# A change to a kernel

A Trainium2 kernel in Tile for eight cores. Each change is traced through the code before it is run; then its result is given, and at the end why.

## The inputs

From the reference program:

~~~python
kernel_name = 'mk_adaln_d1_jaxref_r8_e971c3'
~~~

The reference program's inputs, by name, type and shape, before any split over the cores:

~~~text
L0_attn_x: bfloat16 [1, 2048, 256]
L0_attn_w_qa: bfloat16 [256, 96]
L0_attn_q_a_norm_w: bfloat16 [96]
L0_attn_w_qb: bfloat16 [96, 3072]
L0_attn_w_kva: bfloat16 [256, 128]
L0_attn_kv_a_norm_w: bfloat16 [64]
L0_attn_w_kvb: bfloat16 [64, 4096]
L0_attn_w_o: bfloat16 [2048, 256]
L0_ffn_w_gate: bfloat16 [256, 8]
L0_ffn_wi_0: bfloat16 [8, 256, 128]
L0_ffn_wi_1: bfloat16 [8, 256, 128]
L0_ffn_wo: bfloat16 [8, 128, 256]
L0_c: bfloat16 [1, 256]
L0_wmod: bfloat16 [256, 1536]
~~~

## The kernel

This version passes the check below.

~~~python
from itertools import islice
import numpy as np
import ml_dtypes
import concourse.bass as bass
from concourse import mybir
BF = mybir.dt.bfloat16
F32 = mybir.dt.float32
ALU = mybir.AluOpType
ACTF = mybir.ActivationFunctionType
GROUPS = [list(range(8))]
S, D, H, NB = 2048, 256, 16, 16
QL, KL, DN, DR = 96, 64, 128, 64
SCALE = 1.0 / np.sqrt(192.0)
def input_shard_spec():
    ax = ("core_a", "core_b", "hbm")
    return {
        "L0_attn_w_qb": (None, ax),
        "L0_attn_w_kvb": (None, ax),
        "L0_attn_w_o": (ax, None),
    }
def _tables():
    inv = (1.0 / (10000.0 ** (np.arange(0, DR, 2, dtype=np.float32) / DR))).astype(np.float32)
    fr = np.outer(np.arange(S, dtype=np.float32), inv)
    emb = np.concatenate((fr, fr), -1)
    cos, sin = np.cos(emb), np.sin(emb)
    tok = np.concatenate((cos, sin), -1).reshape(2, 8, 8, 16, 128)
    tok = tok.transpose(2, 1, 3, 0, 4).reshape(8, 128, 2, 128)
    tra = np.stack((cos.T, sin.T), 1).reshape(DR, 2, 4, 512).transpose(2, 0, 1, 3)
    tra = np.concatenate((tra, tra), 1)
    con = np.zeros((128, 11, 128), np.float32)
    con[:, 0] = np.eye(128)
    con[:, 1] = np.triu(np.ones((128, 128)))
    con[:, 2] = -1e30 * np.tril(np.ones((128, 128)), -1)
    for e in range(8):
        con[e, 3 + e, :] = 1.0
    b = ml_dtypes.bfloat16
    return tok.astype(b), tra.astype(b), con.astype(b)
def kernel(tc, ins, outs):
    nc = tc.nc
    out = outs[0][0]
    x = ins["L0_attn_x"][0]
    tok_np, tra_np, con_np = _tables()
    tok_d = nc.inline_tensor(tok_np, name="tok_tab")
    tra_d = nc.inline_tensor(tra_np, name="tra_tab")
    con_d = nc.inline_tensor(con_np, name="con_tab")
    with tc.sbuf_pool(name="w", bufs=1) as wp, tc.sbuf_pool(name="a", bufs=2) as ap_, \
            tc.psum_pool(name="ps", bufs=1) as pp:
        def wt(shape, dt=BF, name=None):
            return wp.tile(shape, dt, name=name)
        def mm_ps(shape, dt=F32):
            return pp.tile(shape, dt, name="mm", tag="mm", bufs=2)
        pid = nc.sync.partition_id()
        xv = x.rearrange("(b r p) d -> r b p d", r=8, p=16)
        idt = wt([128, 3, 128], name="idt")
        esel = wt([128, 8, 128], name="esel")
        xt = [wt([128, D], name=f"xt{j}") for j in range(2)]
        cs = wt([128, 2, 128], name="cs")
        cT = wt([128, 2], name="cT")
        wmA = wt([128, 2, 512], name="wmA")
        wmB = wt([128, 2, 1024], name="wmB")
        wcat = wt([128, 2, 288], name="wcat")
        wqb = wt([QL, 384], name="wqb")
        wkvb = wt([KL, 512], name="wkvb")
        wo_a = wt([128, 2, 256], name="wo_a")
        wqn_b = wt([QL, 1], name="wqn_b")
        wkn_b = wt([KL, 1], name="wkn_b")
        wqn = wt([QL, 1], F32, name="wqn")
        wkn = wt([128, 1], F32, name="wkn")
        tra = [wt([128, 2, 512], name=f"tra{j}") for j in range(4)]
        wg = wt([128, 2, 8], name="wg")
        wi0 = [wt([128, 8, 128], name=f"wi0{k}") for k in range(2)]
        wi1 = [wt([128, 8, 128], name=f"wi1{k}") for k in range(2)]
        wo = wt([128, 8, 256], name="wo")
        wm = ins["L0_wmod"][:, :].rearrange("(k p) n -> p k n", p=128)
        nc.scalar.dma_start(out=cT[:], in_=ins["L0_c"][0].rearrange("(k p) -> p k", p=128))
        nc.scalar.dma_start(out=wmA[:], in_=wm[:, :, 0:512])
        nc.sync.dma_start(out=xt[0][:], in_=xv[bass.ds(pid, 1), 0:8])
        nc.sync.dma_start(out=idt[:], in_=con_d[:, 0:3, :])
        nc.sync.dma_start(out=wcat[:, :, 96:224], in_=ins["L0_attn_w_kva"][:, :].rearrange("(k p) n -> p k n", p=128))
        nc.sync.dma_start(out=wcat[:, :, 0:96], in_=ins["L0_attn_w_qa"][:, :].rearrange("(k p) n -> p k n", p=128))
        nc.sync.dma_start(out=xt[1][:], in_=xv[bass.ds(pid, 1), 8:16])
        nc.sync.dma_start(out=cs[:], in_=tok_d[bass.ds(pid, 1)].rearrange("o p j d -> (o p) j d"))
        nc.gpsimd.dma_start(out=wqn_b[:], in_=ins["L0_attn_q_a_norm_w"][:].rearrange("(p o) -> p o", o=1))
        nc.gpsimd.dma_start(out=wkn_b[:], in_=ins["L0_attn_kv_a_norm_w"][:].rearrange("(p o) -> p o", o=1))
        nc.sync.dma_start(out=wqb[:], in_=ins["L0_attn_w_qb"][:, :])
        nc.sync.dma_start(out=wkvb[:], in_=ins["L0_attn_w_kvb"][:, :])
        nc.sync.dma_start(out=tra[0][:], in_=tra_d[0])
        nc.sync.dma_start(out=tra[1][:], in_=tra_d[1])
        nc.sync.dma_start(out=wmB[:], in_=wm[:, :, 512:1536])
        nc.sync.dma_start(out=wo_a[:], in_=ins["L0_attn_w_o"][:, :].rearrange("(h p) n -> p h n", p=128))
        def after(dma, dep):
            tc.add_manual_dep(dma.ins, dep.ins.name,
                              mybir.DependencyInfo(mybir.DependencyClass.Sync, mybir.DependencyReason.DATA),
                              reason="bulk load after the gather's operands")
        bulk = [
            (tra[2][:], tra_d[2]),
            (wo[:], ins["L0_ffn_wo"][:, :, :].rearrange("e p n -> p e n")),
            (tra[3][:], tra_d[3]),
            (wg[:], ins["L0_ffn_w_gate"][:, :].rearrange("(k p) n -> p k n", p=128)),
            (wi0[0][:], ins["L0_ffn_wi_0"][:, 0:128, :].rearrange("e p m -> p e m")),
            (wi0[1][:], ins["L0_ffn_wi_0"][:, 128:256, :].rearrange("e p m -> p e m")),
            (wi1[0][:], ins["L0_ffn_wi_1"][:, 0:128, :].rearrange("e p m -> p e m")),
            (wi1[1][:], ins["L0_ffn_wi_1"][:, 128:256, :].rearrange("e p m -> p e m")),
            (esel[:], con_d[:, 3:11, :]),
        ]
        def load_after(dep):
            if bulk:
                dst, src = bulk.pop(0)
                after(nc.sync.dma_start(out=dst, in_=src), dep)
        ident = idt[:, 0]
        tri = idt[:, 1]
        nhalf = wt([128, 2], F32, name="nhalf")
        nc.gpsimd.memset(nhalf[:], -0.5)
        th = wt([128, 2], F32, name="th")
        sc2 = wt([128, 2], F32, name="sc2")
        sc = wt([128, 2], name="sc")
        def silu_c():
            nc.scalar.activation(out=th[:], in_=cT[:], func=ACTF.Tanh, scale=0.5)
            nc.vector.scalar_tensor_tensor(out=sc2[:], in0=th[:], scalar=1.0, in1=cT[:], op0=ALU.add, op1=ALU.mult)
            nc.vector.tensor_scalar(out=sc[:], in0=sc2[:], scalar1=0.5, scalar2=None, op0=ALU.mult)
        mod = wt([128, 8], F32, name="mod")
        def modcols(wm_, col0, dst):
            ps = mm_ps([128, 4])
            for m in range(4):
                for k in range(2):
                    nc.tensor.matmul(ps[:, m:m + 1], wm_[:, k, col0 + 128 * m:col0 + 128 * m + 128], sc[:, k:k + 1],
                                     start=(k == 0), stop=(k == 1))
            nc.vector.tensor_copy(out=mod[:, dst:dst + 2], in_=ps[:, 0:2])
            nc.vector.tensor_scalar(out=mod[:, dst + 2:dst + 4], in0=ps[:, 2:4], scalar1=1.0, scalar2=None, op0=ALU.add)
        def rot_cols(dst, src, n):
            d = dst.rearrange("p k (i two) -> p k i two", two=2)
            s = src.rearrange("p k (i two) -> p k i two", two=2)
            nc.gpsimd.tensor_scalar(out=d[:, :, :, 0], in0=s[:, :, :, 1], scalar1=-1.0, scalar2=0.0, op0=ALU.mult, op1=ALU.add)
            nc.gpsimd.tensor_copy(out=d[:, :, :, 1], in_=s[:, :, :, 0])
        def ln_stats(src, sl, tag):
            st = ap_.tile([128, 6], F32, name="st" + tag)
            nc.vector.bn_stats(out=st[sl], in_=src[sl])
            mv = ap_.tile([128, 2], F32, name="mv" + tag)
            nc.vector.bn_aggr(out=mv[sl], in_=st[sl])
            rs = ap_.tile([128, 1], F32, name="rs" + tag)
            nc.gpsimd.tensor_scalar(out=rs[sl], in0=mv[sl, 1:2], scalar1=1e-5, scalar2=None, op0=ALU.add)
            nc.gpsimd.tensor_tensor(out=rs[sl], in0=rs[sl], in1=nhalf[sl, 0:1], op=ALU.pow)
            return mv, rs
        def ln_apply(src, stats, mi, sl, hT, psum, tag, split, mid=None):
            mv, rs = stats
            xn = ap_.tile([128, 256], BF, name="xn" + tag)
            nc.vector.tensor_scalar(out=xn[sl], in0=src[sl], scalar1=mv[sl, 0:1], scalar2=rs[sl], op0=ALU.subtract, op1=ALU.mult)
            if mid:
                mid()
            for k in range(2):
                ps = psum([128, 128], BF)
                nc.tensor.transpose(ps[:, sl], xn[sl, 128 * k:128 * k + 128], idt[sl, 0, sl])
                if k and split:
                    nc.scalar.activation(out=hT[k][:, sl], in_=ps[:, sl], func=ACTF.Identity, scale=mod[:, mi + 3:mi + 4],
                                         bias=mod[:, mi + 1:mi + 2])
                else:
                    nc.vector.tensor_scalar(out=hT[k][:, sl], in0=ps[:, sl], scalar1=mod[:, mi + 2 + k:mi + 3 + k],
                                            scalar2=mod[:, mi + k:mi + k + 1], op0=ALU.mult, op1=ALU.add)
        kq = [wt([128, 8, 128], name=f"kq{i}") for i in range(4)]
        va = [wt([128, 8, 72], name=f"va{j}") for j in range(2)]
        wvo_all = wt([128, 8, 256], name="wvo_all")
        ya = [wt([128, n, 256], name=f"ya{n}{k}") for k, n in enumerate((8, 8))]
        o_in = [wt([128, 8, 128], name=f"oin{g}") for g in range(2)]
        mine = [wt([128, 2, 128], name=f"mine{j}") for j in range(2)]
        kt = [wt([128, 128], name=f"kt{j}") for j in range(2)]
        kT = [wt([128, 4, 8, 16], name=f"kT{i}") for i in range(4)]
        wn = wt([96, 128], name="wn")
        wc = wt([96, 2, 64], name="wc")
        wr = wt([96, 2, 64], name="wr")
        def big(shape, dt=F32):
            return pp.tile(shape, dt, name="s", tag="s", bufs=4)
        def warm(n):
            ps = big([128, 512])
            for _ in range(n):
                nc.tensor.matmul(ps[:], ident, tra[0][:, 0], start=True, stop=True)
        def p1_a(j):
            return ln_stats(xt[j], slice(0, 128), "p")
        def p1_b(j, stats, mid=None):
            hT = [ap_.tile([128, 128], BF, name=f"hT{k}p") for k in range(2)]
            ln_apply(xt[j], stats, 0, slice(0, 128), hT, mm_ps, "p", True, mid)
            return hT
        def p1_c(j, hT):
            y = big([128, 288])
            for k in range(2):
                nc.tensor.matmul(y[:], hT[k][:], wcat[:, k], start=(k == 0), stop=(k == 1))
            ss = ap_.tile([128, 2], F32, name="ss")
            junk = ap_.tile([128, 96], F32, name="junk")
            nc.scalar.activation(out=junk[:], in_=y[:, 0:96], func=ACTF.Square, scale=float(96 ** -0.5), accum_out=ss[:, 0:1])
            nc.scalar.activation(out=junk[:, 0:64], in_=y[:, 96:160], func=ACTF.Square, scale=0.125, accum_out=ss[:, 1:2])
            kr = ap_.tile([128, 128], F32, name="kr")
            nc.vector.tensor_tensor(out=kr[:], in0=y[:, 160:288], in1=cs[:, j], op=ALU.mult)
            nc.vector.tensor_tensor(out=kt[j][:, 64:128], in0=kr[:, 0:64], in1=kr[:, 64:128], op=ALU.add)
            return y, ss
        def p1_r(ss):
            rr = ap_.tile([128, 2], F32, name="rr")
            nc.gpsimd.tensor_scalar(out=rr[:], in0=ss[:], scalar1=1e-6, scalar2=None, op0=ALU.add)
            nc.gpsimd.tensor_tensor(out=rr[:], in0=rr[:], in1=nhalf[:, 0:2], op=ALU.pow)
            return rr
        def p1_d(j, y, rr):
            qn = ap_.tile([128, 96], BF, name="qn")
            nc.vector.tensor_scalar(out=kt[j][:, 0:64], in0=y[:, 96:160], scalar1=rr[:, 1:2], scalar2=None, op0=ALU.mult)
            nc.scalar.activation(out=qn[:], in_=y[:, 0:96], func=ACTF.Copy, scale=rr[:, 0:1])
            return qn
        def p1_e(j, qn):
            psk, psq = big([128, 2, 64], BF), big([128, 2, 64], BF)
            nc.tensor.transpose(psk[:].rearrange("p c n -> p (c n)"), kt[j][:], ident)
            nc.tensor.transpose(psq[0:96].rearrange("p c n -> p (c n)"), qn[:], ident)
            nc.vector.tensor_scalar(out=mine[j][:, :, 0:64], in0=psk[:], scalar1=wkn[:], scalar2=None, op0=ALU.mult)
            nc.scalar.activation(out=mine[j][0:96, :, 64:128], in_=psq[0:96], func=ACTF.Copy, scale=wqn[:])
        cc, sems = None, []
        def send(dst, src, **pat):
            sem = sems.pop(0)
            inc = cc.remote_dma_broadcast_einops(dst, src, remote_sem=sem, **pat)
            cc.wait_inc(sem, inc, acquire=[dst])
        def gather_v(j):
            send(va[j][:, :, 0:64], kt[j][:, 0:64], repeat="R (b p) l -> S (R p) b l", sizes=dict(p=16))
        def gather_kq(j, m):
            send(kq[2 * j + m][:], mine[j][:, m], repeat="R p f -> S p R f")
        def kview(i):
            return kq[i][:, :, 0:64].rearrange("q r (b p) -> q b r p", p=16)
        def absorb_T():
            ps = mm_ps([128, 4, 128], BF)
            for h in range(2):
                nc.tensor.transpose(ps[:, h, 0:96], wqb[:, 192 * h:192 * h + 128], idt[0:96, 0, 0:96])
                nc.tensor.transpose(ps[:, 2 + h, 0:64], wkvb[:, 256 * h:256 * h + 128], idt[0:64, 0, 0:64])
                nc.tensor.transpose(ps[:, 2 + h, 64:128], wkvb[:, 256 * h + 128:256 * h + 256], idt[0:64, 0, 0:64])
            wT = wt([128, 4, 128], name="wT")
            nc.scalar.copy(out=wT[:, 0:2, 0:96], in_=ps[:, 0:2, 0:96])
            nc.scalar.copy(out=wT[:, 2:4], in_=ps[:, 2:4])
            return wT
        def absorb_mm():
            ps = mm_ps([128, 2, 64])
            for h in range(2):
                nc.tensor.matmul(ps[0:96, h], wT[:, h, 0:96], wT[:, 2 + h, 0:64], start=True, stop=True)
            nc.scalar.copy(out=wn[:], in_=ps[0:96].rearrange("p h n -> p (h n)"))
        wog = wt([128, 8, 256], name="wog")
        ga = wt([128, 256], F32, name="ga")
        gb = wt([128, 256], F32, name="gb")
        scb = wt([128, 2, 128], name="scb")
        wkn2 = wt([128, 1], F32, name="wkn2")
        wvo = wt([128, 256], name="wvo")
        def modrow(g, col0):
            ps = mm_ps([128, 256])
            for k in range(2):
                nc.tensor.matmul(ps[:], scb[:, k], wmB[:, k, col0:col0 + 256], start=(k == 0), stop=(k == 1))
            sg = ap_.tile([128, 256], F32, name="sg")
            mg = ap_.tile([128, 256], F32, name="mg")
            nc.vector.tensor_scalar(out=sg[:], in0=ps[:], scalar1=0.0, scalar2=0.5, op0=ALU.is_ge, op1=ALU.subtract)
            nc.vector.tensor_tensor(out=mg[:], in0=ps[:], in1=sg[:], op=ALU.mult)
            nc.vector.scalar_tensor_tensor(out=g[:], in0=mg[:], scalar=0.125, in1=sg[:], op0=ALU.max, op1=ALU.mult)
        def value_out():
            modrow(ga, 0)
            yield
            ps = mm_ps([128, 256])
            for h in range(2):
                nc.tensor.matmul(ps[64 * h:64 * h + 64], wT[:, 2 + h, 64:128], wo_a[:, h], start=True, stop=True)
            nc.vector.scalar_tensor_tensor(out=wvo[:], in0=ps[:], scalar=wkn2[:], in1=ga[:], op0=ALU.mult, op1=ALU.mult)
            send(wvo_all[:], wvo[:], repeat="R p f -> S p R f")
            yield
        def ffn_weights():
            modrow(gb, 768)
            modcols(wmB, 256, 4)
            yield
            for e in range(8):
                nc.gpsimd.tensor_tensor(out=wog[:, e], in0=wo[:, e], in1=gb[:], op=ALU.mult)
        qts = {}
        rcs = wt([128, 4, 2, 4, 1], F32, name="rcs")
        def qproj(i):
            qa = kq[i][0:96, :, 64:128].rearrange("q r (b p) -> q b r p", p=16)
            qt = ap_.tile([128, 2, 512], BF, name="qt")
            qts[i] = qt
            t = []
            for k, w in enumerate((wc, wr)):
                ps = mm_ps([128, 512])
                nc.tensor.matmul(ps[:], w[:].rearrange("p h n -> p (h n)"), qa, start=True, stop=True)
                t_ = ap_.tile([128, 512], BF, name=f"t{k}")
                nc.vector.tensor_tensor(out=t_[:], in0=ps[:], in1=tra[i][:, k], op=ALU.mult)
                t.append(t_)
            yield
            pn = mm_ps([128, 512])
            nc.tensor.matmul(pn[:], wn[:], qa, start=True, stop=True)
            for h in range(2):
                if i < 2:
                    nc.scalar.copy(out=qt[0:64, h], in_=pn[64 * h:64 * h + 64])
                else:
                    nc.vector.tensor_copy(out=qt[0:64, h], in_=pn[64 * h:64 * h + 64])
                nc.vector.tensor_tensor(out=qt[64:128, h], in0=t[0][64 * h:64 * h + 64], in1=t[1][64 * h:64 * h + 64], op=ALU.add)
            yield
        okn = wt([1, 8], F32, name="okn")
        def count_safe():
            f = ap_.tile([128, 32], F32, name="f")
            r = rcs[:].rearrange("p i h s o -> p (i h s o)")
            nc.vector.tensor_scalar(out=f[:], in0=r, scalar1=float(np.exp(-60.0)), scalar2=None, op0=ALU.is_ge)
            f2 = ap_.tile([128, 32], F32, name="f2")
            cnt = ap_.tile([128, 1], F32, name="cnt")
            nc.vector.scalar_tensor_tensor(out=f2[:], in0=r, scalar=float(np.exp(50.0)), in1=f[:], op0=ALU.is_le,
                                           op1=ALU.mult, accum_out=cnt[:])
            cntb = ap_.tile([128, 1], BF, name="cntb")
            nc.vector.tensor_copy(out=cntb[:], in_=cnt[:])
            return cntb
        def share_safe(cntb):
            ps = mm_ps([1, 1])
            nc.tensor.matmul(ps[:], cntb[:], ones[:], start=True, stop=True)
            mine_ok = wt([1, 1], F32, name="mine_ok")
            nc.vector.tensor_copy(out=mine_ok[:], in_=ps[:])
            send(okn[:], mine_ok[:], repeat="R p f -> S p (R f)")
        def unsafe_flag():
            tot = ap_.tile([1, 1], F32, name="tot")
            nc.vector.reduce_sum(out=tot[:], in_=okn[:], axis=mybir.AxisListType.X)
            flag = wt([1, 1], mybir.dt.int32, name="flag")
            nc.vector.tensor_scalar(out=flag[:], in0=tot[:], scalar1=float(8 * 128 * 32), scalar2=None, op0=ALU.is_lt)
            return flag
        def exact(i):
            qt = qts[i]
            mx = ap_.tile([128, 8], F32, name="mx")
            for h in range(2):
                for sb in range(4):
                    part = ap_.tile([128, 4], F32, name="part")
                    for c in range(i + 1):
                        nk = 512 if c < i else 128 * sb + 128
                        ps = big([128, 512])
                        nc.tensor.matmul(ps[:, 0:nk], qt[:, h, 128 * sb:128 * sb + 128],
                                         kT[c][:].rearrange("q b r p -> q (b r p)")[:, 0:nk], start=True, stop=c < i)
                        if c == i:
                            nc.tensor.matmul(ps[:, 128 * sb:nk], idt[:, 2], ident, start=False, stop=True)
                        nc.vector.reduce_max(out=part[:, c:c + 1], in_=ps[:, 0:nk], axis=mybir.AxisListType.X)
                    nc.vector.reduce_max(out=mx[:, 4 * h + sb:4 * h + sb + 1], in_=part[:, 0:i + 1], axis=mybir.AxisListType.X)
            ng = ap_.tile([128, 8], BF, name="ng")
            nc.vector.tensor_scalar(out=ng[:], in0=mx[:], scalar1=-1.0, scalar2=None, op0=ALU.mult)
            ps = mm_ps([8, 128], BF)
            nc.tensor.transpose(ps[:], ng[:], ident)
            ngT = ap_.tile([8, 128], BF, name="ngT")
            nc.vector.tensor_copy(out=ngT[:], in_=ps[:])
            o = pp.tile([128, 2, 512], F32, name="o")
            ot = o[:, :, 0:260].rearrange("p h (s l) -> p h s l", l=65)
            for kb in range(4 * i + 4):
                j, b = divmod(kb, 8)
                r = max(0, kb - 4 * i)
                q0 = 128 * r
                kTb = kT[kb // 4][:, kb % 4].rearrange("q r p -> q (r p)")
                p = ap_.tile([128, 2, 512], BF, name="p", bufs=5)
                for h in range(2):
                    s = big([128, 512])
                    nc.tensor.matmul(s[:, q0:512], kTb, qt[:, h, q0:512], start=True, stop=False)
                    if kb >= 4 * i:
                        nc.tensor.matmul(s[:, q0:q0 + 128], ident, idt[:, 2], start=False, stop=False)
                    for sb in range(r, 4):
                        nc.tensor.matmul(s[:, 128 * sb:128 * sb + 128], esel[0:8, 4 * h + sb], ngT[:], start=False, stop=sb == 3)
                    nc.scalar.activation(out=p[:, h, q0:512], in_=s[:, q0:512], func=ACTF.Exp, scale=float(SCALE))
                for h in range(2):
                    for sb in range(r, 4):
                        nc.tensor.matmul(ot[:, h, sb], p[:, h, 128 * sb:128 * sb + 128], va[j][:, b, 0:65],
                                         start=(kb == 0 and sb == 0), stop=(kb == 4 * i + sb), skip_group_check=True)
            on = ap_.tile([128, 4, 128], BF, name="on")
            rc = rcs[:, i]
            nc.vector.reciprocal(out=rc, in_=ot[:, :, :, 64:65])
            nc.vector.tensor_tensor(out=on[:].rearrange("p s (h l) -> p h s l", h=2), in0=ot[:, :, :, 0:64],
                                    in1=rc.broadcast_to([128, 2, 4, 64]), op=ALU.mult)
            dst = o_in[i // 2][64 * (i % 2):64 * (i % 2) + 64]
            send(dst, on[:], rearrange="R (S p) b l -> S (b p) R l", sizes=dict(p=16))
        def attention():
            todo, o = [], {}
            def mask(i, kb, p):
                if i > 1 and kb >= 4 * i:
                    q0 = 128 * (kb - 4 * i)
                    nc.vector.tensor_tensor(out=p[:, :, q0:q0 + 128], in0=p[:, :, q0:q0 + 128],
                                            in1=idt[:, 1:2].broadcast_to([128, 2, 128]), op=ALU.mult)
            def av(i, kb, p):
                j, b = divmod(kb, 8)
                if kb == 0:
                    o[0] = pp.tile([128, 2, 512], F32, name="o")
                    o[1] = ap_.tile([128, 4, 128], BF, name="on")
                ot = o[0][:, :, 0:260].rearrange("p h (s l) -> p h s l", l=65)
                for h in range(2):
                    for sb in range(max(0, kb - 4 * i), 4):
                        nc.tensor.matmul(ot[:, h, sb], p[:, h, 128 * sb:128 * sb + 128], va[j][:, b, 0:65],
                                         start=(kb == 0 and sb == 0), stop=(kb == 4 * i + sb), skip_group_check=True)
                if kb < 4 * i + 3:
                    return
                on, rc = o[1], rcs[:, i]
                nc.vector.reciprocal(out=rc, in_=ot[:, :, :, 64:65])
                nc.vector.tensor_tensor(out=on[:].rearrange("p s (h l) -> p h s l", h=2), in0=ot[:, :, :, 0:64],
                                        in1=rc.broadcast_to([128, 2, 4, 64]), op=ALU.mult)
                dst = o_in[i // 2][64 * (i % 2):64 * (i % 2) + 64]
                send(dst, on[:], rearrange="R (S p) b l -> S (b p) R l", sizes=dict(p=16))
            for i in range(4):
                for kb in range(4 * i + 4):
                    qt = qts[i]
                    q0 = 128 * max(0, kb - 4 * i)
                    kTb = kT[kb // 4][:, kb % 4].rearrange("q r p -> q (r p)")
                    neg = kb >= 4 * i and i < 2
                    p = ap_.tile([128, 2, 512], BF, name="p", bufs=5)
                    for h in range(2):
                        s = big([128, 512])
                        nc.tensor.matmul(s[:, q0:512], kTb, qt[:, h, q0:512], start=True, stop=not neg)
                        if neg:
                            nc.tensor.matmul(s[:, q0:q0 + 128], ident, idt[:, 2], start=False, stop=True)
                        ex = nc.scalar.activation(out=p[:, h, q0:512], in_=s[:, q0:512], func=ACTF.Exp, scale=float(SCALE))
                    if i:
                        load_after(ex)
                    todo.append((i, kb, p))
                    yield i, kb
                    if len(todo) > 1:
                        mask(*todo[-2])
                    if len(todo) > 2:
                        av(*todo.pop(0))
            mask(*todo[-1])
            while todo:
                av(*todo.pop(0))
        ones = wt([128, 1], name="ones")
        nc.vector.memset(ones[:], 1.0)
        x1s = [wt([128, 256], F32, name=f"x1{g}") for g in range(2)]
        hTs = [[wt([128, 128], name=f"hT{g}{k}") for k in range(2)] for g in range(2)]
        def project(g, sl, tail=False):
            n = sl.stop - sl.start
            tag = f"o{g}{sl.start}"
            psb = big if tail else mm_ps
            oT = ap_.tile([128, 8, n], BF, name="oT" + tag, bufs=1)
            for q in range(2):
                ps = psb([128, 4, n], BF)
                for r in range(4):
                    nc.tensor.transpose(ps[:, r], o_in[g][sl, 4 * q + r], idt[sl, 0, sl])
                if q and tail:
                    nc.scalar.copy(out=oT[:, 4 * q:4 * q + 4], in_=ps[:])
                else:
                    nc.vector.tensor_copy(out=oT[:, 4 * q:4 * q + 4], in_=ps[:])
            yield
            ps = psb([128, 256])
            for r in range(8):
                nc.tensor.matmul(ps[sl], oT[:, r], wvo_all[:, r], start=(r == 0), stop=(r == 7))
                if r == 3 and not tail:
                    yield
            nc.vector.tensor_tensor(out=x1s[g][sl], in0=ps[sl], in1=xt[g][sl], op=ALU.add)
            stats = ln_stats(x1s[g], sl, tag)
            yield
            yield
            yield
            ln_apply(x1s[g], stats, 4, sl, hTs[g], psb, tag, tail)
            yield
        def ffn(g, tail=False, mid=None):
            hT, x1 = hTs[g], x1s[g]
            tag = f"f{g}"
            psb = big if tail else mm_ps
            def small(shape, dt=F32, nm=""):
                return ap_.tile(shape, dt, name=nm + tag, bufs=1)
            def hidden(ww, q):
                hh = psb([128, 4, 128])
                for e in range(4):
                    for k in range(2):
                        nc.tensor.matmul(hh[:, e], ww[k][:, 4 * q + e], hT[k][:], start=(k == 0), stop=(k == 1))
                return hh
            yield
            lg = mm_ps([128, 8])
            for k in range(2):
                nc.tensor.matmul(lg[:], hT[k][:], wg[:, k], start=(k == 0), stop=(k == 1))
            ls = small([128, 8], nm="ls")
            nc.vector.tensor_copy(out=ls[:], in_=lg[:])
            m8 = small([128, 8], nm="m8")
            nc.vector.max(out=m8[:], in_=ls[:])
            ex = small([128, 8], nm="ex")
            nc.vector.tensor_scalar(out=ex[:], in0=ls[:], scalar1=m8[:, 0:1], scalar2=None, op0=ALU.subtract)
            ee = small([128, 8], nm="ee")
            nc.scalar.activation(out=ee[:], in_=ex[:], func=ACTF.Exp)
            gg, gs, gn = small([128, 8], nm="gg"), small([128, 1], nm="gs"), small([128, 8], BF, nm="gn")
            gT = small([8, 128], BF, nm="gT")
            it = small([128, 8, 128], BF, nm="it")
            def gates():
                nc.vector.scalar_tensor_tensor(out=gg[:], in0=ls[:], scalar=m8[:, 1:2], in1=ee[:], op0=ALU.is_ge, op1=ALU.mult, accum_out=gs[:])
                nc.vector.reciprocal(out=gs[:], in_=gs[:])
                nc.vector.tensor_scalar(out=gn[:], in0=gg[:], scalar1=gs[:], scalar2=2.0, op0=ALU.mult, op1=ALU.mult)
            def gatesT():
                ps = mm_ps([8, 128], BF)
                nc.tensor.transpose(ps[:], gn[:], ident)
                nc.vector.tensor_copy(out=gT[:], in_=ps[:])
            def gate_rows(q):
                G = mm_ps([128, 4, 128])
                for e in range(4):
                    nc.tensor.matmul(G[:, e], esel[0:8, 4 * q + e], gT[:], start=True, stop=True)
                return G
            def glu(tt, h0, h1, q):
                aa = ap_.tile([128, 4, 128], BF, name="aa")
                nc.vector.scalar_tensor_tensor(out=aa[:], in0=tt[:], scalar=1.0, in1=h0[:], op0=ALU.add, op1=ALU.mult)
                bb = ap_.tile([128, 4, 128], BF, name="bb")
                nc.vector.tensor_tensor(out=bb[:], in0=aa[:], in1=h1[:], op=ALU.mult)
                return bb
            bb = []
            if tail:
                hs, tt, h1s, bbs = [], [], [], []
                for q in range(2):
                    hs.append((hidden(wi0, q), hidden(wi1, q)))
                    tt_ = ap_.tile([128, 4, 128], BF, name="tt")
                    nc.scalar.activation(out=tt_[:], in_=hs[q][0][:], func=ACTF.Tanh, scale=0.5)
                    tt.append(tt_)
                    h1_ = ap_.tile([128, 4, 128], BF, name="h1")
                    nc.scalar.copy(out=h1_[:], in_=hs[q][1][:])
                    h1s.append(h1_)
                gates()
                bbs.append(glu(tt[0], hs[0][0], h1s[0], 0))
                gatesT()
                if mid:
                    mid()
                Gs = []
                for q in range(2):
                    G = gate_rows(q)
                    g_ = ap_.tile([128, 4, 128], BF, name="Gs")
                    nc.scalar.copy(out=g_[:], in_=G[:])
                    Gs.append(g_)
                bbs.append(glu(tt[1], hs[1][0], h1s[1], 1))
                for q in range(2):
                    nc.vector.tensor_tensor(out=it[:, 4 * q:4 * q + 4], in0=bbs[q][:], in1=Gs[q][:], op=ALU.mult)
            else:
                for q in range(2):
                    h0 = hidden(wi0, q)
                    tt_ = ap_.tile([128, 4, 128], BF, name="tt")
                    nc.scalar.activation(out=tt_[:], in_=h0[:], func=ACTF.Tanh, scale=0.5)
                    if q == 0:
                        gates()
                    yield
                    h1 = hidden(wi1, q)
                    yield
                    bb.append(glu(tt_, h0, h1, q))
                gatesT()
                yield
                for q in range(2):
                    G = gate_rows(q)
                    nc.vector.tensor_tensor(out=it[:, 4 * q:4 * q + 4], in0=bb[q][:], in1=G[:], op=ALU.mult)
                    yield
            ps = psb([128, 256])
            for e in range(8):
                nc.tensor.matmul(ps[:], it[:, e], wog[:, e], start=(e == 0), stop=(e == 7))
            ym = small([128, 256], BF, nm="ym")
            nc.vector.tensor_tensor(out=ym[:], in0=ps[:], in1=x1[:], op=ALU.add)
            for q in range(2 if tail else 1):
                nb = 4 if tail else 8
                rows = slice(64 * q, 64 * q + 16 * nb)
                send(ya[g][:, 4 * q:4 * q + nb], ym[rows], repeat="R (b p) f -> S (R p) b f", sizes=dict(p=16))
                r0 = 1024 * g + 512 * q
                nc.sync.dma_start(out=out[r0:r0 + 128 * nb].rearrange("(b q) d -> q b d", q=128), in_=ya[g][:, 4 * q:4 * q + nb])
            yield
        side = []
        def step():
            while side:
                try:
                    next(side[0])
                    return
                except StopIteration:
                    side.pop(0)
        def drain(g):
            for _ in g:
                pass
        ET = mybir.EngineType
        shared = [t[:] for t in (*kq, *ya, *o_in, wvo_all, okn)] + [t[:, :, 0:64] for t in va]
        with tc.manual_schedule(engines={ET.PE, ET.Activation, ET.DVE, ET.Pool}), \
                tc.collective(replica_groups=GROUPS, shared_outs=shared, sems=15) as cc:
            sems = list(cc.sems)
            silu_c()
            for j in range(2):
                nc.gpsimd.memset(mine[j][96:128, :, 64:128], 0.0)
                nc.gpsimd.memset(va[j][:, :, 64:65], 1.0)
            for k in range(2):
                nc.vector.tensor_copy(out=scb[:, k], in_=sc[:, k:k + 1].broadcast_to([128, 128]))
            nc.vector.memset(wkn[:], 1.0)
            nc.vector.tensor_copy(out=wkn[0:64], in_=wkn_b[:])
            st0 = p1_a(0)
            modcols(wmA, 0, 0)
            rot_cols(wcat[:, :, 224:288], wcat[:, :, 160:224], 64)
            st1 = []
            h0_ = p1_b(0, st0, lambda: st1.extend(p1_a(1)))
            nc.vector.tensor_copy(out=wqn[:], in_=wqn_b[:])
            for h in range(2):
                nc.vector.tensor_scalar(out=wkn2[64 * h:64 * h + 64], in0=wkn_b[:], scalar1=4.0, scalar2=None, op0=ALU.mult)
            y0, ss0 = p1_c(0, h0_)
            rr0 = p1_r(ss0)
            h1_ = p1_b(1, st1)
            qn0 = p1_d(0, y0, rr0)
            y1, ss1 = p1_c(1, h1_)
            gather_v(0)
            p1_e(0, qn0)
            gather_kq(0, 0)
            gather_kq(0, 1)
            rr1 = p1_r(ss1)
            wqbr = wqb[:].rearrange("p (h n) -> p h n", h=2)[:, :, 128:192]
            nc.gpsimd.tensor_copy(out=wc[:], in_=wqbr)
            rot_cols(wr[:], wqbr, 64)
            wT = absorb_T()
            qn1 = p1_d(1, y1, rr1)
            absorb_mm()
            p1_e(1, qn1)
            gather_kq(1, 0)
            gather_v(1)
            gather_kq(1, 1)
            warm(2)
            nc.vector.tensor_copy(out=kT[0][:], in_=kview(0))
            drain(qproj(0))
            warm(2)
            def kcopies(*js):
                for i in js:
                    nc.vector.tensor_copy(out=kT[i][:], in_=kview(i))
                yield
            qp = [None] + [qproj(i) for i in (1, 2, 3)]
            pre = [project(0, slice(0, 128)), project(1, slice(0, 64)), project(1, slice(64, 128), True)]
            f0 = ffn(0)
            side.extend((qp[1], kcopies(1), value_out(), qp[2], kcopies(2, 3), ffn_weights(), qp[3], pre[0], islice(f0, 7), pre[1]))
            for i, kb in attention():
                if i == 0 or 1 < kb < 14:
                    step()
                if i == 3 and kb > 12:
                    warm(1)
                if kb == 4 * i + 3 and i < 3:
                    drain(qp[i + 1])
            while side:
                step()
            drain(f0)
            warm(2)
            next(pre[2])
            warm(1)
            next(pre[2])
            cntb = count_safe()
            warm(3)
            share_safe(cntb)
            warm(3)
            drain(pre[2])
            warm(1)
            flag = []
            drain(ffn(1, True, lambda: flag.append(unsafe_flag())))
        bad = nc.values_load(flag[0][0:1, 0:1], min_val=0, max_val=1)
        with tc.If(bad != 0):
            with tc.collective(replica_groups=GROUPS, shared_outs=[t[:] for t in (*ya, *o_in)], sems=7) as cc:
                sems = list(cc.sems)
                for i in range(4):
                    drain(qproj(i))
                    exact(i)
                for g in range(2):
                    drain(project(g, slice(0, 128)))
                    drain(ffn(g, g == 1))
~~~

## The check

Each version is built for the chip and then run in the instruction-level simulator with its race detector on. The run must end, and the outputs must be finite and agree with the reference within bounds. A version can fail by a data race, a semaphore race, a deadlock, NaN or inf, wrong values, a read of memory that it has not written, or a refusal by the build. The simulator fills memory that was never written with NaN and refuses most reads of bytes that still belong to an earlier tile. Tile gives a tile its slot at its first write; tiles of one tag take their slots in the order in which the code first writes them, while other ready work may be reordered; a deadlock over slots is found when the kernel is built. The race detector takes semaphore waits and drains, with what follows from them, as order. Queue order serves between TensorE's matmuls and transposes, except in the row-tile case below; on another engine it does not order a compute instruction's write after an earlier compute instruction's read, whatever the distance. It also counts as data races, when nothing orders them, two engines on one PSUM bank and 32-partition quadrant, reads included; two matmuls from different row tiles of one tiling mode into one bank and quadrant; and two Pool instructions in which different Q7 cores both read or both write the same 16 partitions, the cores being counted from each operand's start partition. A wait on an engine's compute instruction covers its earlier compute instructions. Most reads of SBUF or PSUM bytes last written under another tensor's name are refused, padding included.

## Change 1, to the kernel above

~~~diff
--- before.py
+++ after.py
@@ -187,10 +187,11 @@
             junk = ap_.tile([128, 96], F32, name="junk")
             nc.scalar.activation(out=junk[:], in_=y[:, 0:96], func=ACTF.Square, scale=float(96 ** -0.5), accum_out=ss[:, 0:1])
             nc.scalar.activation(out=junk[:, 0:64], in_=y[:, 96:160], func=ACTF.Square, scale=0.125, accum_out=ss[:, 1:2])
+            return y, ss
+        def p1_k(j, y):
             kr = ap_.tile([128, 128], F32, name="kr")
             nc.vector.tensor_tensor(out=kr[:], in0=y[:, 160:288], in1=cs[:, j], op=ALU.mult)
             nc.vector.tensor_tensor(out=kt[j][:, 64:128], in0=kr[:, 0:64], in1=kr[:, 64:128], op=ALU.add)
-            return y, ss
         def p1_r(ss):
             rr = ap_.tile([128, 2], F32, name="rr")
             nc.gpsimd.tensor_scalar(out=rr[:], in0=ss[:], scalar1=1e-6, scalar2=None, op0=ALU.add)
@@ -262,12 +263,12 @@
             modcols(wmB, 256, 4)
             yield
             for e in range(8):
-                nc.gpsimd.tensor_tensor(out=wog[:, e], in0=wo[:, e], in1=gb[:], op=ALU.mult)
+                more.append(lambda e=e: nc.gpsimd.tensor_tensor(out=wog[:, e], in0=wo[:, e], in1=gb[:], op=ALU.mult))
         qts = {}
         rcs = wt([128, 4, 2, 4, 1], F32, name="rcs")
         def qproj(i):
             qa = kq[i][0:96, :, 64:128].rearrange("q r (b p) -> q b r p", p=16)
-            qt = ap_.tile([128, 2, 512], BF, name="qt")
+            qt = ap_.tile([128, 2, 512], BF, name="qt", bufs=4)
             qts[i] = qt
             t = []
             for k, w in enumerate((wc, wr)):
@@ -537,8 +538,10 @@
                 r0 = 1024 * g + 512 * q
                 nc.sync.dma_start(out=out[r0:r0 + 128 * nb].rearrange("(b q) d -> q b d", q=128), in_=ya[g][:, 4 * q:4 * q + nb])
             yield
-        side = []
+        side, more = [], []
         def step():
+            if more:
+                more.pop(0)()
             while side:
                 try:
                     next(side[0])
@@ -560,24 +563,26 @@
             for k in range(2):
                 nc.vector.tensor_copy(out=scb[:, k], in_=sc[:, k:k + 1].broadcast_to([128, 128]))
             nc.vector.memset(wkn[:], 1.0)
-            nc.vector.tensor_copy(out=wkn[0:64], in_=wkn_b[:])
             st0 = p1_a(0)
             modcols(wmA, 0, 0)
             rot_cols(wcat[:, :, 224:288], wcat[:, :, 160:224], 64)
             st1 = []
             h0_ = p1_b(0, st0, lambda: st1.extend(p1_a(1)))
+            nc.vector.tensor_copy(out=wkn[0:64], in_=wkn_b[:])
             nc.vector.tensor_copy(out=wqn[:], in_=wqn_b[:])
             for h in range(2):
                 nc.vector.tensor_scalar(out=wkn2[64 * h:64 * h + 64], in0=wkn_b[:], scalar1=4.0, scalar2=None, op0=ALU.mult)
             y0, ss0 = p1_c(0, h0_)
+            h1_ = p1_b(1, st1)
+            p1_k(0, y0)
             rr0 = p1_r(ss0)
-            h1_ = p1_b(1, st1)
             qn0 = p1_d(0, y0, rr0)
+            gather_v(0)
             y1, ss1 = p1_c(1, h1_)
-            gather_v(0)
             p1_e(0, qn0)
             gather_kq(0, 0)
             gather_kq(0, 1)
+            p1_k(1, y1)
             rr1 = p1_r(ss1)
             wqbr = wqb[:].rearrange("p (h n) -> p h n", h=2)[:, :, 128:192]
             nc.gpsimd.tensor_copy(out=wc[:], in_=wqbr)
@@ -600,9 +605,9 @@
             qp = [None] + [qproj(i) for i in (1, 2, 3)]
             pre = [project(0, slice(0, 128)), project(1, slice(0, 64)), project(1, slice(64, 128), True)]
             f0 = ffn(0)
-            side.extend((qp[1], kcopies(1), value_out(), qp[2], kcopies(2, 3), ffn_weights(), qp[3], pre[0], islice(f0, 7), pre[1]))
+            side.extend((qp[1], kcopies(1), qp[2], value_out(), kcopies(2, 3), ffn_weights(), qp[3], pre[0], islice(f0, 7), pre[1]))
             for i, kb in attention():
-                if i == 0 or 1 < kb < 14:
+                if i == 0 or 1 < kb < 14 and (i, kb) != (1, 7):
                     step()
                 if i == 3 and kb > 12:
                     warm(1)
~~~

### Trace

1. The diff, hunk by hunk.
   - `p1_c` loses its `kr` pair, which becomes `p1_k(j, y)`. It touches tag `kr`, `kt[j][:, 64:128]` and the `y` tile in PSUM tag `s`.
   - `ffn_weights` appends eight `wog` multiplies to `more` and no longer issues them.
   - `qt` gets `bufs=4`.
   - `step()` pops one entry of `more` before it advances `side`.
   - The `wkn[0:64]` copy moves behind `p1_b(0, ...)`. `h1_ = p1_b(1, st1)` moves ahead of `p1_r(ss0)`. `gather_v(0)` moves ahead of `p1_c(1, h1_)`. The `p1_k` calls are placed.
   - `side` puts `qp[2]` before `value_out()`, and the step at (1, 7) is skipped.

2. Is `kt[j]` complete before it is read? `p1_k(0, y0)` writes columns 64:128 and `p1_d(0, ...)` writes 0:64. `gather_v(0)` reads only 0:64, and `p1_e(0, qn0)` transposes the whole tile after both. For j=1, `p1_k(1, y1)` and `p1_d(1, ...)` both precede `p1_e(1, qn1)`. Closed by those positions.

3. Do the longer lives of `y0` and `y1` block tag `s` (4 slots)? First writes go y0, y1, psk0, psq0, psk1, psq1. psk1 and psq1 reuse slots of the first four; the last readers of y0 are in `p1_d(0, ...)`, and those of y1 are in `p1_d(1, ...)`. Both precede those transposes in program order, so no cycle forms. `kr`, `ss`, `rr` and `qn` keep two buffers for two uses.

4. `wkn` is read only by `p1_e`. Its `memset` and its copy both come earlier and run on VectorE, where Tile places the order. `wqn` and `wkn2` do not change. Pool still issues rr0, rr1, the `wc` copy and `rot_cols(wr...)` in that order.

5. Space for `qt`: [128, 2, 512] in bf16 is 2048 bytes per partition, so two more slots add 4096 bytes. The `w` pool sums to about 80 KB and the `a` pool to some tens of KB, against the roughly 208 KiB usable that the Trainium skill's SBUF page gives. The margin is far more than 5 KiB.

6. Semaphores: `sems.pop(0)` runs 6 times for the gathers, 1 for `wvo_all`, 4 in attention, 1 in `ffn(0)`, 1 in `share_safe` and 2 in the tail, 15 in all. That equals `sems=15`. Every core runs the same program, so the reordering is the same on each.

7. Run `side` by hand. `qproj` yields twice, `kcopies` once, `value_out` twice, `ffn_weights` once. Steps happen at (0,0) to (0,3), then (1,2) to (1,6), then (2,2) to (2,11), and so on.
   - Step 1 at (0,0): `qp[1]` to its first yield.
   - Step 2 at (0,1): `qp[1]` to its second yield.
   - Step 3 at (0,2): `qp[1]` ends, and `kcopies(1)` runs to its yield.
   - Step 4 at (0,3): `kcopies(1)` ends, and `qp[2]`, now next, runs to its first yield.
   - Step 5 at (1,2): `qp[2]` to its second yield.
   - Step 6 at (1,3): `qp[2]` ends, and `value_out` runs to its first yield.
   - Steps 7, 8 and 9: `wvo_all` send, `kcopies(2, 3)`, `ffn_weights` to its yield at (1,6).
   - Step 10 at (2,2): the eight lambdas are queued, and `qp[3]` starts.

8. Are the operands of `qp[2]` present at step 4? Its first part does `nc.vector.tensor_tensor(out=t_[:], in0=ps[:], in1=tra[i][:, k], op=ALU.mult)` with i=2, so it reads `tra[2]`. `kq[2]` comes from `gather_kq(1, 0)`, sent earlier; `wc` and `wr` are written earlier.

   `tra[2]` differs. Only `tra[0]` and `tra[1]` are loaded up front. `(tra[2][:], tra_d[2])` is the first entry of `bulk`, and `bulk` is consumed only by `load_after(ex)` under `if i:` in `attention()`. For i=0 nothing is popped. The first pop is at (1,0), just before that yield, and step 4 runs at the yield of (0,3).

9. Does anything write `tra[2]` earlier? `warm` reads `tra[0]`, and no memset names `tra[2]`. The only write of that tile is the bulk DMA. In program order both VectorE reads of `tra[2]` come before the DMA that writes it, so Tile can only see a later write after a read; it cannot make the read wait for data.

   In the earlier order, step 4 went to `value_out`, and `qp[2]` began at step 6, (1,3). By then `tra[2]`, `wo`, `tra[3]` and `wg` had been popped at (1,0), (1,1), (1,2) and (1,3). The swap therefore moves the read across its load.

10. Does `qp[3]` suffer the same? It starts at (2,2), and `tra[3]` is popped at (1,2). That closes.

11. Deferred `wog`: the pops run at steps 11 to 18, (2,3) to (2,10). `wo` is loaded at (1,1), and `gb` is written at step 9. `f0` takes its first trip at step 18, and its reads of `wog` come after its eighth yield, in `drain(f0)`. All eight writes come first.

12. `pre[0]` starts at step 12, (2,4). The send of i=1 is issued by `av(1, 7)` after the yield of (2,1). `pre[1]` starts at step 25, (3,7), after the send of i=2 that follows (3,1). `wvo_all` is sent at step 7, before `project(0, ...)` reads it. These places hold.

13. Weighing: the one fault is the `tra[2]` read at (0,3), emitted before the tile's only writer at (1,0). It is certain on every schedule, because program order fixes it. The read meets bytes never written under that tile. NaN in `t0` and `t1` would be the consequence if such a read were let through, but the refusal of an unwritten read comes first. The forecast is a read of unwritten memory.

Verdict before the run: it reads memory that it has not written, or goes out of bounds (chance of passing: 3 in 100).

### Result

The version read memory that it had not written, or went out of bounds.

~~~text
concourse.bass_interp.WorkerFailure: Worker process crashed during simulation: 1 (exit code 1), 2 (exit code 1), 3 (exit code 1), 5 (exit code 1), 6 (exit code 1), 7 (exit code 1), 8 (exit code 1)
Worker 1 raised RuntimeError: Attempt to read data for sbuf tensor tra2_123 (id: 24) accessed memory that's uninitialized
(The other workers' errors are in this exception's `raised`, and on stderr.)
~~~

## Trying a fix

Steps 8 and 9 found it: the message's `tra2_123` on worker 1 is `tra[2]`, read by `qp[2]` at (0,3), before its first write at (1,0). One pop of `bulk` at (0,0) supplies the load and keeps the new order of `side`.

~~~diff
--- before.py
+++ after.py
@@ -398,5 +398,5 @@
                             nc.tensor.matmul(s[:, q0:q0 + 128], ident, idt[:, 2], start=False, stop=True)
                         ex = nc.scalar.activation(out=p[:, h, q0:512], in_=s[:, q0:512], func=ACTF.Exp, scale=float(SCALE))
-                    if i:
+                    if i or kb == 0:
                         load_after(ex)
                     todo.append((i, kb, p))
~~~

The DMA of `tra[2]` now precedes its readers in the code, so Tile makes them wait. It depends only on an Exp of (0,0), ahead of `qp[2]` on every queue, so no cycle forms. The other eight loads move one block earlier, to (1,0) through (1,7), still before their readers. Semaphores and space stay the same. A second fault hidden by the refused read, among the deferred `wog` writes or the moved sends, is the remaining risk. Chance of passing: 90 in 100.

The patched version passed the check.

The run confirms that the earlier load of `tra[2]` closes the fault; the patched version was not run on a chip. The patch cures it, since the read now waits for its DMA, and keeps `qp[2]` ahead of `value_out()`. It gives up some deferral of the bulk loads: that of `tra[2]` comes four blocks earlier, at (0,0) instead of (1,0), and each of the other eight comes one block earlier. Another place to mend, not run, is an up-front load of `tra[2]` beside `tra[1]`, with its `bulk` entry removed. No run tested the other hunks alone.

## Why change 1 failed

Tile derives its waits from the order in which the code accesses a tile, so a read gets no wait on a load traced later. The order comes from the code; the refusal is the simulator's.

Before the change, `value_out()` took two trips ahead of `qp[2]`, which protected the same `if i:`.

A chip would be harmed too (not run): the product would take whatever those SBUF bytes held in place of the cos/sin table, spoiling the queries of block 2.

The trace in hindsight. Steps 8 and 9 decided it, and they hold.

The step counts of 7, 11 and 12, the 15 semaphores and the 4096 bytes were recounted and hold.

The result settles that the refusal comes before any NaN; the NaN in `t0` and `t1` of step 13 is not run. The pass of the patched version bears out that the other moves (`p1_k`, `wkn`, the queued `wog` multiplies) pass this check together. The trace named no second fault, and the run showed none.

To carry over. When generators in a step list are reordered while loads are popped from a separate list by the loop, recount at which trip each moved reader starts and at which trip its operand's load is issued. The load must come first in the code's order, since Tile adds no wait for a write traced later.
